# Gated hyper-connection FFN, projection, selective scan and second FFN in float32

A Trainium2 kernel in raw Bass, and a series of changes to it. Each change is traced through the code, then its result is given.

The kernel runs four programs in turn: an FFN with stream mixing, a projection, a selective scan and the FFN again, joined by the DRAM scratch tensors `x1`, `normed`, `projected` and `x2`. In the FFN the vector engine computes row statistics into `m.row`, the scalar engine normalises the rows, and the tensor engine transposes each group of 512 rows through the PSUM list `tp` and forms 24 logits per token. `weights_of` turns the logits into mixing coefficients in `m5` and `h_post`, GPSIMD expands them into block matrices, and matmuls through `xp`, `yp` and `op` produce the mixed rows that the scalar engine stores. Every engine has its own instruction stream, and counting semaphores order them. Several semaphores start with a credit from `sem_inc` that stands for buffers free at the start.

## The inputs

The reference program's inputs, by name, type and shape:

~~~text
L0_attn_x: float32 [2, 2048, 2048]
L0_attn_A_log: float32 [2048, 16]
L0_attn_D: float32 [2048]
L0_attn_x_proj_w: float32 [96, 2048]
L0_attn_dt_proj_w: float32 [2048, 64]
L0_attn_dt_proj_b: float32 [2048]
L0_ffn_W_res: float32 [16, 2048]
L0_ffn_W_pre: float32 [4, 2048]
L0_ffn_W_post: float32 [4, 2048]
L0_ffn_H_res_base: float32 [4, 4]
L0_ffn_H_pre_base: float32 [4]
L0_ffn_H_post_base: float32 [4]
L0_ffn_gate: float32 [1]
L0_ffn_W_branch: float32 [512, 512]
~~~

## The kernel

This version passes the check below. Parts that the changes do not touch are left out, as marked.

~~~python
from contextlib import ExitStack
import concourse.bass as bass
from concourse import mybir
F32 = mybir.dt.float32
ALU = mybir.AluOpType
ACT = mybir.ActivationFunctionType
AX = mybir.AxisListType
P = 128
BATCH, SEQ, D = 2, 2048, 2048
TOKENS = BATCH * SEQ
STREAMS = 4
W = D // STREAMS
KB = W // P
DT = D // P
TPR = P // STREAMS
Q = 4
GT = Q * TPR
G = 8
R = G * Q
BLOCKS = TOKENS // (G * GT)
GH = 2 * G
HALVES = TOKENS // (GH * GT)
RING = 4
S = 16
RANK = 64
NP = RANK + 2 * S
NL = 24
T = 512
CHUNKS = TOKENS // T
CPB = SEQ // T
LN_EPS = 1e-5
RMS_EPS = 1.1920929e-07
TAU_INV = 10.0
ITERS_PER_ABSORB = 7
ABSORBS = 7
ASKS = 6 + 2 * ABSORBS
STEPS = 22 + (6 * ITERS_PER_ABSORB - 1) * ABSORBS
EXP_AND_LN = "natural_log_exp_and_others"
ONE, TWO = 1, 2
C_IDENT = 0
C_HALF = C_IDENT + P
C_SEL = C_HALF + 8
C_STREAM = C_SEL + Q * P
C_TOKEN = C_STREAM + STREAMS
C_COLS = C_TOKEN + TPR
class Memory:
    def __init__(self, nc, ctx, tag):
        self.nc, self.ctx, self.tag = nc, ctx, tag
    def sb(self, name, shape):
        return self.ctx.enter_context(self.nc.sbuf_tensor(f"{self.tag}_{name}", shape, F32))
    def ps(self, name, shape):
        return self.ctx.enter_context(self.nc.psum_tensor(f"{self.tag}_{name}", shape, F32))
def signals(nc, ctx, tag, names, pairs=("stored",)):
    s = {n: ctx.enter_context(nc.semaphore(f"{tag}_{n}")) for n in names}
    for n in pairs:
        s[n] = [ctx.enter_context(nc.semaphore(f"{tag}_{n}{h}")) for h in range(2)]
    return s
class Chain:
    def __init__(self, eng, sem, base):
        self.eng, self.sem, self.base, self.steps = eng, sem, base, 0
    def done(self, ins):
        ins.then_inc(self.sem, 1)
        self.steps += 1
    def wait(self):
        self.eng.wait_ge(self.sem, self.base + self.steps)
    def then(self, ins):
        self.done(ins)
        self.wait()
def bcast(ap, shape):
    return ap.broadcast_to(shape)
def row_statistics(nc, e, m, s, rows, b, rms):
    V = nc.vector
# ... lines 73 to 116 left out
    for k in range(n):
        ins = V.transpose(m.rowt[:, k, :], m.tokx[:, 8 * k:8 * k + 8, :].rearrange("p t j -> p (t j)"))
        c.then(ins) if k == n - 1 else c.done(ins)
    V.tensor_copy(m.row[:, 0:n, bass.ds(b * R, R)], m.rowt[:, 0:n, :]).then_inc(s["row"], 1)
    assert c.steps == (28 if rms else 20), c.steps
def normalise(nc, m, tile, r):
    return nc.scalar.activation(tile, tile, ACT.Identity, scale=m.row[:, 1, bass.ds(r, 1)],
                                bias=m.row[:, 2, bass.ds(r, 1)])
def load_groups(sp, s, rows, src):
    for h in range(2):
        sp.sem_inc(s["loaded"][h], 16)
    def load(n, h):
        sp.wait_ge(s["loaded"][h], (n // 2 + 1) * 16)
        sp.dma_start(rows[:, bass.ds((n % (2 * G)) * Q, Q), :],
                     rows_of(src, n)).then_inc(s["loaded"][h], 16)
# ... lines 132 to 134 left out
    with sp.Fori(G, BLOCKS * G // 2, 1) as i:
        for h in range(2):
            sp.wait_ge(s["tp_full"], (i * 2 + h - 2 * G + 1) * KB)
            load(i * 2 + h, h)
def rows_of(x, n):
    return x[bass.ts(n, Q * P), :].rearrange("(q p) c -> p q c", p=P)
# ... lines 141 to 153 left out
def pool_roots(nc, e, m, s, b, rms):
    e.wait_ge(s["ve"], (b * 2 if rms else b) + 1)
    nc.gpsimd.tensor_tensor(m.pow1[:, :], m.ve[:, :], m.minus_half, ALU.pow).then_inc(s["pow"], 1)
    if rms:
        e.wait_ge(s["ve"], b * 2 + 2)
        nc.gpsimd.tensor_tensor(m.pow2[:, :], m.msq[:, :], m.minus_half, ALU.pow).then_inc(s["pow"], 1)
def ffn_program(nc, tag, s, src, dst, consts, w_logit, base, gate, w_branch):
    with ExitStack() as ctx:
        m = Memory(nc, ctx, tag)
        V, A, PE, POOL = nc.vector, nc.scalar, nc.tensor, nc.gpsimd
# ... lines 164 to 172 left out
        xT = ring[:, 0:2 * Q, :].rearrange("p (h a) (b t) -> p h (a b) t", h=2, t=GT)
        wl = m.sb("wl", [P, DT, NL])
        wb = m.sb("wb", [P, KB, W])
        base_b = m.sb("base_b", [P, NL])
        gate_b, ge, gs, g_half, i_half = (
            m.sb(n, [P, 1]) for n in ("gate_b", "ge", "gs", "g_half", "i_half"))
        lg = m.sb("lg", [P, HALVES * GH, NL])
        z, pr, tmp = (m.sb(n, [P, GH, 16]) for n in ("z", "pr", "tmp"))
        uv, luv = (m.sb(n, [P, 2, GH, 4]) for n in ("uv", "luv"))
        sm = m.sb("sm", [P, GH, 4])
        hp = m.sb("hp", [P, 2 * GH, 4])
        hpm = m.sb("hpm", [P, 2 * GH])
        h5 = m.sb("h5", [P, GH, 5, 4])
        h_post = m.sb("h_post", [P, HALVES * GH, 4])
        rep = m.sb("rep", [P, GH * 5, 4])
        m5 = m.sb("m5", [P, Q, HALVES * GH, 5])
        dsc = m.sb("dsc", [P, GH * Q])
        dm = m.sb("dm", [P, Q, GH, 4])
        mix_blk = m.sb("mix_blk", [P, 2, Q, TPR, 4])
        pre_blk = m.sb("pre_blk", [P, 2, Q, TPR])
        post_blk = m.sb("post_blk", [P, 2, Q * TPR, 4])
        xpT = m.sb("xpT", [P, KB * GT])
        y_sb = m.sb("y_sb", [P, 2, W])
        lp = m.ps("lp", [P, NL])
        rp = m.ps("rp", [P, GH * 20])
        xp = m.ps("xp", [P, W])
        yp = m.ps("yp", [P, W])
        op = [m.ps(f"op{i}", [P, W]) for i in range(2)]
        tp = [m.ps("tp0", [P, W]), m.ps("tp1", [P, W]), xp, yp]
        block = ctx.enter_context(nc.Block())
        @block.sync
        def _(sp):
            sp.dma_start(const[:, :], consts).then_inc(s["const"], 16)
            sp.dma_start(wl[:, :, :], w_logit).then_inc(s["weights"], 16)
            sp.dma_start(wb[:, :, :], w_branch).then_inc(s["weights"], 16)
            sp.dma_start(base_b[:, :], base.partition_broadcast(P)).then_inc(s["weights"], 16)
            sp.dma_start(gate_b[:, :], gate.partition_broadcast(P)).then_inc(s["weights"], 16)
            load_groups(sp, s, xh, src)
            def load_again(n, h):
                sp.wait_ge(s["again"][h], (n // 2 + 1) * 16)
                sp.dma_start(ring[:, bass.ds((n % RING) * Q, Q), :],
                             rows_of(src, n)).then_inc(s["again"][h], 16)
            for h in range(2):
                sp.sem_inc(s["again"][h], 16)
            sp.wait_ge(s["logits"], TWO + HALVES * GH)
            for n in range(RING):
                load_again(n, n % 2)
            with sp.Fori(RING // 2, GH // 2, 1) as i:
                for h in range(2):
                    sp.wait_ge(s["stored"][h], (i - RING // 2) * 16 + 32)
                    load_again(i * 2 + h, h)
        def slot_rows(n):
            return (ring, (n % RING) * Q) if n < GH else (xh, (n - GH) * Q)
        @block.gpsimd
        def _(pool):
            pool.wait_ge(s["const"], 16)
            with pool.Fori(0, BLOCKS, 1) as b:
                pool_roots(nc, pool, m, s, b, True)
            def build_pre(n, h, half):
                pool.wait_ge(s["coef"], half + 1)
                pool.wait_ge(s["xp_full"], n + 1)
                POOL.tensor_tensor(
                    pre_blk[:, h, :, :], bcast(token_mask.unsqueeze(1), [P, Q, TPR]),
                    bcast(m5[:, :, bass.ds(n, 1), 4], [P, Q, TPR]), ALU.mult).then_inc(s["pre_blk"], 1)
            def build_mix(n, h):
                pool.wait_ge(s["blk_free"], n + 1)
                for q in range(Q):
                    POOL.tensor_tensor(
                        mix_blk[:, h, q, :, :], bcast(token_mask.unsqueeze(2), [P, TPR, 4]),
                        bcast(m5[:, q, bass.ds(n, 1), 0:4], [P, TPR, 4]),
                        ALU.mult).then_inc(s["mix_blk"], 1)
                POOL.tensor_tensor(
                    post_blk[:, h, :, :], bcast(ident.unsqueeze(2), [P, P, 4]),
                    bcast(h_post[:, bass.ds(n, 1), :], [P, P, 4]), ALU.mult).then_inc(s["post_blk"], 1)
            build_pre(0, 0, 0)
            for half in range(HALVES):
                with pool.Fori(half * GH // 2, (half + 1) * GH // 2 - 1, 1) as i:
                    for h in range(2):
                        build_pre(i * 2 + h + 1, 1 - h, half)
                        build_mix(i * 2 + h, h)
                end = (half + 1) * GH
                build_pre(end - 1, 1, half)
                build_mix(end - 2, 0)
                build_mix(end - 1, 1)
                if half + 1 < HALVES:
                    build_pre(end, 0, half + 1)
        @block.tensor
        def _(pe):
            pe.wait_ge(s["const"], 16)
            pe.wait_ge(s["weights"], 64)
            pe.sem_inc(s["logits"], TWO)
            pe.sem_inc(s["xp_full"], TWO)
            pe.sem_inc(s["y_full"], ONE)
            def logits(half):
                for g in range(GH + 1):
                    n = half * GH + g
                    if g < GH:
                        pe.wait_ge(s["norm"], n * Q + Q)
                        for k in range(KB):
                            pe.wait_ge(s["xT_in"], n * KB + k + 1)
                            for q in range(Q):
                                mm = PE.transpose(tp[k][:, q * P:(q + 1) * P],
                                                  xh[:, g * Q + q, k * P:(k + 1) * P], ident)
                            mm.then_inc(s["tp_full"], 1)
                    if g >= 1:
                        pe.wait_ge(s["xT_in"], KB + n * KB)
                        pe.wait_ge(s["lg_in"], n)
                        for d in range(DT):
                            mm = PE.matmul(lp[:, :], xT[:, (g - 1) % 2, d, :], wl[:, d, :],
                                           start=(d == 0), stop=(d == DT - 1))
                        mm.then_inc(s["logits"], 1)
            def coefficients_to_rows(half):
                pe.wait_ge(s["h5"], half + 1)
                for q in range(Q):
                    pe.wait_ge(s["rp_free"], half * Q + q + 1)
                    PE.matmul(rp[:, :], sel[:, q, :], h5[:, :, :, :].rearrange("p g i j -> p (g i j)"),
                              start=True, stop=True).then_inc(s["rp_full"], 1)
            def mix(half):
                def pre_mix(n):
                    rows, r = slot_rows(n)
                    if half == 0:
                        pe.wait_ge(s["norm_again"], n * Q + Q)
                    pe.wait_ge(s["pre_blk"], n + 1)
                    pe.wait_ge(s["xpT_in"], n + 1)
                    for k in range(KB):
                        for q in range(Q):
                            mm = PE.matmul(xp[:, k * GT + q * TPR:k * GT + (q + 1) * TPR],
                                           rows[:, r + q, k * P:(k + 1) * P], pre_blk[:, n % 2, q, :],
                                           start=True, stop=True)
                    mm.then_inc(s["xp_full"], 1)
                def branch(n):
                    pe.wait_ge(s["xpT_in"], ONE + n + 1)
                    pe.wait_ge(s["y_in"], n + 1)
                    for k in range(KB):
                        mm = PE.matmul(yp[:, :], xpT[:, k * GT:(k + 1) * GT], wb[:, k, :],
                                       start=(k == 0), stop=(k == KB - 1))
                    mm.then_inc(s["y_full"], 1)
                def mix_rows(n, q):
                    rows, r = slot_rows(n)
# ... lines 312 to 316 left out
                    PE.matmul(op[q % 2][:, :], mix_blk[:, n % 2, q, :, :].rearrange("p t i -> p (t i)"),
                              rows[:, r + q, :], start=True, stop=False)
                    PE.matmul(op[q % 2][:, :], post_blk[:, n % 2, q * TPR:(q + 1) * TPR, :]
                              .rearrange("p t i -> p (t i)"), y_sb[:, n % 2, :],
                              start=False, stop=True).then_inc(s["o_full"], 1)
# ... lines 322 to 325 left out
                    if n + 1 < end:
                        pre_mix(n + 1)
                    mix_rows(n, 0)
                    mix_rows(n, 1)
                    if n + 1 < end:
                        branch(n + 1)
                    mix_rows(n, 2)
                    mix_rows(n, 3)
            for half in range(HALVES):
                logits(half)
            for half in range(HALVES):
                coefficients_to_rows(half)
                mix(half)
        @block.scalar
        def _(act):
            act.preload_act_table_set(EXP_AND_LN)
            act.wait_ge(s["weights"], 64)
            A.activation(ge[:, :], gate_b[:, :], ACT.Exp, scale=-1.0).then_inc(s["gate"], 1)
            act.sem_inc(s["xT_in"], KB)
            act.sem_inc(s["lg_in"], ONE)
            act.sem_inc(s["xpT_in"], ONE)
            act.sem_inc(s["y_in"], ONE)
            act.sem_inc(s["o_out"], TWO)
            act.sem_inc(s["blk_free"], TWO)
            act.sem_inc(s["stored"][0], 16)
            act.sem_inc(s["stored"][1], 16)
            def transposed(n, h):
                act.wait_ge(s["logits"], n + 1)
                for k in range(KB):
                    act.wait_ge(s["tp_full"], n * KB + k + 1)
                    A.activation(xT[:, h, k::KB, :],
                                 tp[k][:, :].rearrange("p (n j) -> p j n", j=STREAMS),
                                 ACT.Copy).then_inc(s["xT_in"], 1)
            def logits_in(n):
                act.wait_ge(s["logits"], TWO + n + 1)
                A.activation(lg[:, bass.ds(n, 1), :], lp[:, :].unsqueeze(1), ACT.Copy).then_inc(s["lg_in"], 1)
            def normalise_group(n):
                act.wait_ge(s["row"], n // G + 1)
                for q in range(Q):
                    normalise(nc, m, xh[:, bass.ds((n % GH) * Q + q, 1), :], n * Q + q).then_inc(s["norm"], 1)
            def pair(n, first=False, begin=False, end=False):
                if begin:
                    normalise_group(n)
                    normalise_group(n + 1)
                if not end:
                    normalise_group(n + 2)
                transposed(n, 0)
                if not first:
                    logits_in(n - 1)
                if not end:
                    normalise_group(n + 3)
                transposed(n + 1, 1)
                logits_in(n)
            def normalise_again(n, h):
                act.wait_ge(s["again"][h], 16 + (n // 2 + 1) * 16)
                for q in range(Q):
                    normalise(nc, m, ring[:, bass.ds((n % RING) * Q + q, 1), :],
                              n * Q + q).then_inc(s["norm_again"], 1)
# ... lines 384 to 390 left out
            def absorb_functions(half, a):
                act.wait_ge(s["ask"], half * ASKS + 6 + a * 2 + 1)
                A.activation(luv[:, :, :, :], uv[:, :, :, :], ACT.Ln).then_inc(s["given"], 1)
                act.wait_ge(s["ask"], half * ASKS + 6 + a * 2 + 2)
                A.activation(pr[:, :, :], z[:, :, :], ACT.Exp).then_inc(s["given"], 1)
            def pre_mixed(n):
                act.wait_ge(s["xp_full"], TWO + n + 1)
                act.wait_ge(s["y_full"], n + 1)
                A.activation(xpT[:, :], xp[:, :], ACT.Copy).then_inc(s["xpT_in"], 1)
            def branched(n, h):
                act.wait_ge(s["y_full"], ONE + n + 1)
                A.activation(y_sb[:, h, :], yp[:, :], ACT.Copy).then_inc(s["y_in"], 1)
            def mixed(n, h, half, last=False, ahead=True):
                rows, r = (ring, (n % RING) * Q) if half == 0 else (xh, (n - GH) * Q)
# ... lines 405 to 408 left out
                for q in range(Q):
# ... lines 410 to 412 left out
                    A.activation(rows[:, bass.ds(r + q, 1), :], op[q % 2][:, :].unsqueeze(1), ACT.Identity,
                                 bias=m.row[:, 0, bass.ds(n * Q + q, 1)]).then_inc(s["o_out"], 1)
                act.sem_inc(s["blk_free"], 1)
                act.wait_ge(s["o_out"], TWO + n * Q + Q)
                act.wait_ge(s["stored"][h], (n // 2 + 1) * 16)
                act.dma_start(rows_of(dst, n), rows[:, bass.ds(r, Q), :]).then_inc(s["stored"][h], 16)
# ... lines 419 to 457 left out
        def _(dve):
# ... lines 459 to 461 left out
            c0 = Chain(dve, s["setup"], 0)
            dve.wait_ge(s["gate"], 1)
            c0.then(V.tensor_scalar(gs[:, :], ge[:, :], 1.0, None, ALU.add))
            c0.then(V.reciprocal(ge[:, :], gs[:, :]))
# ... lines 466 to 468 left out
            def by_row(t):
                return t[:, :, :].rearrange("p g (i j) -> p g i j", i=4)
            def by_col(t):
                return t[:, :, :].rearrange("p g (i j) -> p g j i", i=4)
            def over(v):
                return bcast(v.unsqueeze(3), g4)
            def weights_of(half):
# ... lines 476 to 478 left out
                def ask(ins):
                    nonlocal asked
                    ins.then_inc(s["ask"], 1)
                    asked += 1
                    dve.wait_ge(s["given"], half * ASKS + asked)
# ... lines 484 to 530 left out
                        absorb(a)
                else:
                    with dve.Fori(0, ABSORBS, 1) as a:
                        absorb(a)
                c.steps += (6 * ITERS_PER_ABSORB - 1) * ABSORBS
                dve.wait_ge(s["given"], half * ASKS + ASKS)
                c.done(V.tensor_copy(h5[:, :, 4, :], hv[:, :, 0, :]))
                c.done(V.tensor_scalar(h_post[:, groups, :], hv[:, :, 1, :], 0.5, None, ALU.mult))
                V.tensor_scalar(h5[:, :, 0:4, :].rearrange("p g i j -> p g (i j)"), pr[:, :, :],
                                g_half[:, 0:1], None, ALU.mult).then_inc(s["h5"], 1)
                for q in range(Q):
                    dve.wait_ge(s["rp_full"], half * Q + q + 1)
                    c.then(V.tensor_tensor(rep[:, :, :], rp[:, :].rearrange("p (n j) -> p n j", j=4),
                                           bcast(stream_mask.unsqueeze(1), [P, GH * 5, 4]), ALU.mult))
                    dve.sem_inc(s["rp_free"], 1)
                    c.then(V.tensor_reduce(m5[:, q, groups, :].rearrange("p g i -> p (g i)"),
                                           rep[:, :, :], AX.X, ALU.add))
                mh = m5[:, :, groups, :]
                ms = m.row[:, 3, half * GH * Q:(half + 1) * GH * Q]
                std = m.row[:, 4, half * GH * Q:(half + 1) * GH * Q]
                c.then(V.tensor_tensor(mh, mh, bcast(
                    ms.rearrange("p (g q) -> p q g", q=Q).unsqueeze(3), [P, Q, GH, 5]), ALU.mult))
                c.then(V.scalar_tensor_tensor(dsc[:, :], ms, i_half[:, 0:1], std, ALU.mult, ALU.add))
                c.then(V.tensor_tensor(dm[:, :, :, :],
                                       bcast(dsc[:, :].rearrange("p (g q) -> p q g", q=Q).unsqueeze(3), [P, Q, GH, 4]),
                                       bcast(stream_mask.unsqueeze(1).unsqueeze(1), [P, Q, GH, 4]), ALU.mult))
                mx = m5[:, :, groups, 0:4]
                V.tensor_tensor(mx, mx, dm[:, :, :, :], ALU.add).then_inc(s["coef"], 1)
                assert asked == 5 and c.steps == STEPS, (asked, c.steps)
            with dve.Fori(0, BLOCKS - 1, 1) as b:
                row_statistics(nc, dve, m, s, xh, b, True)
            for half in range(HALVES):
                weights_of(half)
FFN_SIGNALS = ["const", "weights", "coef", "blk_free", "pre_blk", "mix_blk", "post_blk", "norm", "norm_again",
               "tp_full", "xT_in", "logits", "lg_in", "h5", "rp_free", "rp_full", "xp_full", "xpT_in",
               "y_full", "y_in", "o_full", "o_out", "gate", "ask", "given", "setup", "sink",
               "bn", "stat", "ve", "pow", "row"]
def project_program(nc, tag, s, src, normed, projected, consts, w_proj):
    with ExitStack() as ctx:
        m = Memory(nc, ctx, tag)
        V, A, PE = nc.vector, nc.scalar, nc.tensor
# ... lines 572 to 577 left out
        CG = T // GT
# ... lines 579 to 583 left out
        FOUR = len(tp)
        @block.sync
        def _(sp):
            sp.dma_start(const[:, :], consts[:, 0:C_SEL]).then_inc(s["const"], 16)
            sp.dma_start(wp[:, :, :], w_proj).then_inc(s["weights"], 16)
            load_groups(sp, s, xh, src)
        @block.gpsimd
        def _(pool):
            pool.wait_ge(s["const"], 16)
            with pool.Fori(0, BLOCKS, 1) as b:
                pool_roots(nc, pool, m, s, b, False)
        @block.vector
        def _(dve):
            dve.wait_ge(s["const"], 16)
            with dve.Fori(0, BLOCKS, 1) as b:
                row_statistics(nc, dve, m, s, xh, b, False)
        @block.tensor
        def _(pe):
            pe.wait_ge(s["const"], 16)
            pe.wait_ge(s["weights"], 16)
            for b in range(BLOCKS):
                for g in range(G):
                    n = b * G + g
                    pe.wait_ge(s["norm"], n * Q + Q)
                    for k in range(KB):
                        pe.wait_ge(s["xT_in"], n * KB + k + 1)
                        for q in range(Q):
                            mm = PE.transpose(tp[k][:, q * P:(q + 1) * P],
                                              xh[:, (b % 2) * R + g * Q + q, k * P:(k + 1) * P], ident)
                        mm.then_inc(s["tp_full"], 1)
                    if g % CG == CG - 1:
                        c = n // CG
                        pe.wait_ge(s["xT_in"], FOUR + (n + 1) * KB)
                        pe.wait_ge(s["proj_in"], c + 1)
                        for d in range(DT):
                            mm = PE.matmul(pp[c % 2][:, :], wp[:, d, :], xT[:, d, c % 2, :],
                                           start=(d == 0), stop=(d == DT - 1))
                        mm.then_inc(s["proj_full"], 1)
        @block.scalar
        def _(act):
            act.sem_inc(s["xT_in"], FOUR)
            act.sem_inc(s["proj_in"], TWO)
            act.sem_inc(s["stored"][0], 16)
            act.sem_inc(s["stored"][0], 16)
            act.sem_inc(s["stored"][1], 16)
            def normalise_group(n):
                act.wait_ge(s["row"], n // G + 1)
                for q in range(Q):
                    normalise(nc, m, xh[:, bass.ds((n % (2 * G)) * Q + q, 1), :],
                              n * Q + q).then_inc(s["norm"], 1)
            with act.Fori(0, BLOCKS, 1) as b:
                normalise_group(b * G)
                normalise_group(b * G + 1)
                for h in range(2):
                    c = b * 2 + h
                    for g in range(CG):
                        n = c * CG + g
                        if h * CG + g + 2 < G:
                            normalise_group(n + 2)
                        for k in range(KB):
                            act.wait_ge(s["tp_full"], n * KB + k + 1)
                            if g == 0 and k == 0:
                                act.wait_ge(s["stored"][0], (c + 1) * 16)
                                act.wait_ge(s["proj_in"], c + 1)
                            A.activation(xT[:, k::KB, h, g * GT:(g + 1) * GT],
                                         tp[k][:, :].rearrange("p (n j) -> p j n", j=STREAMS),
                                         ACT.Copy).then_inc(s["xT_in"], 1)
                    act.wait_ge(s["xT_in"], FOUR + (c + 1) * CG * KB)
                    act.dma_start(normed[bass.ts(c, DT * P), :].rearrange("(d p) t -> p d t", p=P),
                                  xT[:, :, h, :]).then_inc(s["stored"][0], 16)
                    act.wait_ge(s["proj_full"], c + 1)
                    act.wait_ge(s["stored"][1], (c + 1) * 16)
                    A.activation(proj[:, :], pp[h][:, :], ACT.Copy).then_inc(s["proj_in"], 1)
                    act.wait_ge(s["proj_in"], TWO + c + 1)
                    act.dma_start(projected[:, bass.ts(c, T)], proj[:, :]).then_inc(s["stored"][1], 16)
            act.wait_ge(s["stored"][0], 32 + 16 * CHUNKS)
            act.wait_ge(s["stored"][1], 16 + 16 * CHUNKS)
PROJECT_SIGNALS = ["const", "weights", "norm", "tp_full", "xT_in", "proj_full", "proj_in",
                   "bn", "stat", "ve", "pow", "row"]
C_CHAN = S + 2
HSLOTS = 8
GSLOTS = 4
ASLOTS = 3
K = CHUNKS * DT
def scan_program(nc, tag, s, x_in, normed, projected, x_out, consts, channels, w_dt, keep):
    with ExitStack() as ctx:
        m = Memory(nc, ctx, tag)
        V, A, PE, POOL = nc.vector, nc.scalar, nc.tensor, nc.gpsimd
        ident = m.sb("ident", [P, P])
        keep_sb = m.sb("keep", [P, K])
        bc = m.sb("bc", [P, 2, 2 * S, T])
        dt_in = m.sb("dt_in", [RANK, 2, T])
        xn = m.sb("xn", [P, 2, T])
        x_blk = m.sb("x_blk", [P, 2, T // P, P])
        chan = m.sb("chan", [P, 2, C_CHAN])
        wdt = m.sb("wdt", [RANK, 2, P])
        neg_a = m.sb("neg_a", [P, 2, S])
        mag, ex, rl, ln1p = (m.sb(n, [P, T]) for n in ("mag", "ex", "rl", "ln1p"))
        neg_dt = m.sb("neg_dt", [P, 2, T])
        diag_d = m.sb("diag_d", [P, 2, P])
        h_last = m.sb("h_last", [P, DT, S])
        h_first = m.sb("h_first", [P, 2, S])
        bx = m.sb("bx", [P, ASLOTS, T])
# ... lines 687 to 689 left out
        o_sb = m.sb("o_sb", [P, 2, T // P, P])
        decay = [m.ps(f"decay{i}", [P, T]) for i in range(ASLOTS)]
        u = m.ps("u", [P, T])
        acc = [m.ps(f"acc{i}", [P, T]) for i in range(2)]
# ... lines 694 to 698 left out
        def token_block(x, k):
            return x[bass.ds((k // DT) * T, T), bass.ds((k % DT) * P, P)].rearrange("(a p) c -> p a c", p=P)
        def reuse(n):
            return ASLOTS if n == 0 else 1
        @block.sync
        def _(sp):
            def load(k, h):
                sp.wait_ge(s["diag"], k + 1)
                sp.dma_start(chan[:, h, :], channels[bass.ts(k % DT, P), :]).then_inc(s["params"][h], 16)
                sp.dma_start(wdt[:, h, :], w_dt[bass.ts(k % DT, RANK), :]).then_inc(s["params"][h], 16)
                sp.wait_ge(s["skip"], k + 1)
                sp.dma_start(xn[:, h, :], normed[bass.ts(k, P), :]).then_inc(s["xn"][h], 16)
                sp.wait_ge(s["turned"], k + 1)
                sp.dma_start(x_blk[:, h, :, :], token_block(x_tok, k)).then_inc(s["x_blk"][h], 16)
            def load_chunk(c):
                sp.dma_start(dt_in[:, bass.ds(c % 2, 1), :],
                             projected[0:RANK, bass.ts(c, T)].unsqueeze(1)).then_inc(s["chunk"], 16)
                sp.dma_start(bc[:, bass.ds(c % 2, 1), :, :],
                             projected[RANK:NP, bass.ts(c, T)].unsqueeze(0).partition_broadcast(P)
                             ).then_inc(s["chunk"], 16)
            sp.dma_start(ident[:, :], consts[:, C_IDENT:C_IDENT + P]).then_inc(s["const"], 16)
            sp.dma_start(keep_sb[:, :], keep).then_inc(s["const"], 16)
            load_chunk(0)
            with sp.Fori(0, CHUNKS - 1, 1) as c:
                for h in range(2):
                    load(c * DT + h, h)
                sp.wait_ge(s["chunk"], c * 32 + 32)
                sp.wait_ge(s["scaled"], HSLOTS + c * DT * S)
                load_chunk(c + 1)
                with sp.Fori(1, DT // 2, 1) as i:
                    for h in range(2):
                        load(c * DT + i * 2 + h, h)
            with sp.Fori(0, DT // 2, 1) as i:
                for h in range(2):
                    load((CHUNKS - 1) * DT + i * 2 + h, h)
        @block.scalar
        def _(act):
            act.preload_act_table_set(EXP_AND_LN)
            act.sem_inc(s["dt_read"], ONE)
            act.sem_inc(s["y_in"], ONE)
            act.sem_inc(s["turned_in"], ONE)
            act.sem_inc(s["stored"][0], 16)
            act.sem_inc(s["stored"][1], 16)
            def softplus(k, h):
                act.wait_ge(s["params"][h], (k // 2) * 32 + 32)
                A.activation(neg_a[:, h, :], chan[:, h, 0:S], ACT.Exp).then_inc(s["neg_a"], 1)
                act.wait_ge(s["dt_raw"], k + 1)
                A.activation(mag[:, :], dt_raw[:, :], ACT.Abs, bias=chan[:, h, S + 1:S + 2]).then_inc(s["soft"], 1)
                act.wait_ge(s["neg_dt"], k + 1)
                A.activation(rl[:, :], dt_raw[:, :], ACT.Relu, bias=chan[:, h, S + 1:S + 2]).then_inc(s["dt_read"], 1)
                act.wait_ge(s["soft"], k * 3 + 1)
                A.activation(ex[:, :], mag[:, :], ACT.Exp, scale=-1.0).then_inc(s["soft"], 1)
                act.wait_ge(s["soft"], k * 3 + 2)
                A.activation(ln1p[:, :], ex[:, :], ACT.Ln, bias=1.0).then_inc(s["soft"], 1)
            def step(k, h, first=False, last=False):
                act.wait_ge(s["neg_a"], k + 1)
                act.wait_ge(s["neg_dt"], ONE + k + 1)
                for n in range(S):
                    U = k * S + n
                    act.wait_ge(s["scan"], U + reuse(n))
                    A.activation(decay[n % ASLOTS][:, :], neg_dt[:, h, :], ACT.Exp,
                                 scale=neg_a[:, h, n:n + 1]).then_inc(s["decay"], 1)
                    if n == 6 and not first:
                        copy_sum(k - 1, 1 - h)
                    if n == 9 and not last:
                        softplus(k + 1, 1 - h)
                    if n == 12 and not first:
                        copy_turned(k - 1, 1 - h)
            def copy_sum(k, h):
                act.wait_ge(s["summed"], GSLOTS + (k + 1) * S)
                act.wait_ge(s["turned"], TWO + k)
                A.activation(y_sb[:, :], acc[h][:, :], ACT.Copy).then_inc(s["y_in"], 1)
            def copy_turned(k, h):
                act.wait_ge(s["turned"], TWO + k + 1)
                act.wait_ge(s["stored"][h], (k // 2) * 16 + 16)
                A.activation(o_sb[:, h, :, :].rearrange("p a c -> p (a c)"), turned[:, :],
                             ACT.Copy).then_inc(s["turned_in"], 1)
                act.wait_ge(s["turned_in"], ONE + k + 1)
                act.dma_start(token_block(out_tok, k), o_sb[:, h, :, :]).then_inc(s["stored"][h], 16)
            softplus(0, 0)
            step(0, 0, first=True)
            with act.Fori(0, (K - 2) // 2, 1) as i:
                step(i * 2 + 1, 1)
                step(i * 2 + 2, 0)
            step(K - 1, 1, last=True)
            copy_sum(K - 1, 1)
            copy_turned(K - 1, 1)
            for h in range(2):
                act.wait_ge(s["stored"][h], 16 + 16 * K // 2)
        @block.vector
        def _(dve):
# ... lines 790 to 808 left out
            def step(k, h, first=False, last=False):
                slot = (k // DT) % 2
                def make_input(n):
                    U = k * S + n
                    dve.wait_ge(s["scan"], U + reuse(n))
                    V.tensor_tensor(bx[:, n % ASLOTS, :], u[:, :], bc[:, bass.ds(slot, 1), n, :]
                                    .rearrange("p a t -> p (a t)"), ALU.mult).then_inc(s["bx"], 1)
                def scan(n):
                    U = k * S + n
# ... lines 818 to 824 left out
                    V.tensor_tensor_scan(hs[:, n % HSLOTS, :], decay[n % ASLOTS][:, :], bx[:, n % ASLOTS, :],
                                         h_first[:, h, n:n + 1], ALU.mult, ALU.add).then_inc(s["scan"], 1)
                def save(k, half):
                    dve.wait_ge(s["scan"], ASLOTS + k * S + (half + 1) * HSLOTS)
                    V.tensor_scalar(h_last[:, bass.ds(k % DT, 1), half * HSLOTS:(half + 1) * HSLOTS],
                                    hs[:, :, T - 1].unsqueeze(1), 1.0, None, ALU.mult).then_inc(s["state"], 1)
                dve.wait_ge(s["chunk"], (k // DT) * 32 + 32)
                dve.wait_ge(s["u"], k + 1)
                make_input(0)
# ... lines 834 to 857 left out
        def _(pool):
            pool.sem_inc(s["scaled"], HSLOTS)
            with pool.Fori(0, K // 2, 1) as i:
                for h in range(2):
                    k = i * 2 + h
                    for n in range(S):
                        U = k * S + n
                        pool.wait_ge(s["summed"], U + 1)
                        pool.wait_ge(s["scan"], ASLOTS + U + 1)
                        POOL.tensor_tensor(ch[:, n % GSLOTS, :], hs[:, n % HSLOTS, :],
                                           bc[:, bass.ds((k // DT) % 2, 1), S + n, :]
                                           .rearrange("p a t -> p (a t)"), ALU.mult).then_inc(s["scaled"], 1)
        @block.tensor
        def _(pe):
            pe.sem_inc(s["summed"], GSLOTS)
            pe.sem_inc(s["turned"], TWO)
            pe.sem_inc(s["skip"], TWO)
            pe.wait_ge(s["const"], 32)
            def raw_dt(k, h):
                pe.wait_ge(s["params"][h], (k // 2) * 32 + 32)
                pe.wait_ge(s["chunk"], (k // DT) * 32 + 32)
                pe.wait_ge(s["dt_read"], k + 1)
                PE.matmul(dt_raw[:, :], wdt[:, h, :], dt_in[:, bass.ds((k // DT) % 2, 1), :]
                          .rearrange("p a t -> p (a t)"), start=True, stop=True).then_inc(s["dt_raw"], 1)
            def turn(k, h):
                pe.wait_ge(s["turned_in"], k + 1)
                pe.wait_ge(s["y_in"], ONE + k + 1)
                pe.wait_ge(s["x_blk"][h], (k // 2) * 16 + 16)
                PE.matmul(turned[:, :], ident[:, :], x_blk[:, h, :, :].rearrange("p a c -> p (a c)"),
                          start=True, stop=False)
                for a in range(T // P):
                    mm = PE.matmul(turned[:, a * P:(a + 1) * P], y_sb[:, a * P:(a + 1) * P], ident[:, :],
                                   start=False, stop=(a == T // P - 1))
                mm.then_inc(s["turned"], 1)
            def step(k, h, first=False, last=False):
                pe.wait_ge(s["diag"], TWO + k + 1)
                pe.wait_ge(s["u"], k + 1)
                pe.wait_ge(s["xn"][h], (k // 2) * 16 + 16)
                if not first:
                    pe.wait_ge(s["y_in"], k)
                PE.matmul(acc[h][:, :], diag_d[:, h, :], xn[:, h, :], start=True,
                          stop=False).then_inc(s["skip"], 1)
                for n in range(S):
                    pe.wait_ge(s["scaled"], HSLOTS + k * S + n + 1)
                    mm = PE.matmul(acc[h][:, :], ident[:, :], ch[:, n % GSLOTS, :],
                                   start=False, stop=(n == S - 1))
                    mm.then_inc(s["summed"], 1)
                    if n == 2 and not last:
                        raw_dt(k + 1, 1 - h)
                    if n == 5 and not first:
                        turn(k - 1, 1 - h)
            raw_dt(0, 0)
            step(0, 0, first=True)
            with pe.Fori(0, (K - 2) // 2, 1) as i:
                step(i * 2 + 1, 1)
                step(i * 2 + 2, 0)
            step(K - 1, 1, last=True)
            turn(K - 1, 1)
SCAN_SIGNALS = ["const", "chunk", "turned", "dt_read", "y_in", "turned_in", "neg_a", "dt_raw", "soft",
                "neg_dt", "scan", "decay", "state", "first", "skip", "diag", "bx", "u", "scaled", "summed"]
def build(nc, x, w_logit, base, gate, w_branch, w_proj, channels, w_dt, consts, keep, out):
    def scratch(name, shape):
        return nc.dram_tensor(name, shape, F32, kind="Internal").ap()
    x1, x2 = (scratch(n, [TOKENS * STREAMS, W]) for n in ("x1", "x2"))
    normed = scratch("normed", [K * P, T])
    projected = scratch("projected", [NP, TOKENS])
    with ExitStack() as ctx:
        ffn1, ffn2 = (signals(nc, ctx, n, FFN_SIGNALS, ("stored", "loaded", "again")) for n in ("ffn1", "ffn2"))
        project = signals(nc, ctx, "project", PROJECT_SIGNALS, ("stored", "loaded"))
        scan = signals(nc, ctx, "scan", SCAN_SIGNALS, ("stored", "params", "xn", "x_blk"))
        ffn_program(nc, "ffn1", ffn1, x, x1, consts, w_logit, base, gate, w_branch)
        project_program(nc, "project", project, x1, normed, projected, consts, w_proj)
        scan_program(nc, "scan", scan, x1, normed, projected, x2, consts, channels, w_dt, keep)
        ffn_program(nc, "ffn2", ffn2, x2, out, consts, w_logit, base, gate, w_branch)
def constants():
    import numpy as np
    p = np.arange(P)
    c = np.zeros((P, C_COLS), np.float32)
    c[:, C_IDENT:C_IDENT + P] = p[:, None] == p[None, :]
    for q in range(Q):
        c[:, C_SEL + q * P:C_SEL + (q + 1) * P] = p[:, None] == q * TPR + p[None, :] // STREAMS
    c[:, C_STREAM:C_STREAM + STREAMS] = p[:, None] % STREAMS == np.arange(STREAMS)
    c[:, C_TOKEN:C_TOKEN + TPR] = p[:, None] // STREAMS == np.arange(TPR)
    c[:, C_HALF:C_SEL] = -0.5
    keep = np.ones((P, K), np.float32)
    keep[:, np.arange(K) // DT % CPB == 0] = 0.0
    return c, keep
def kernel(L0_attn_x, L0_attn_A_log, L0_attn_D, L0_attn_x_proj_w, L0_attn_dt_proj_w, L0_attn_dt_proj_b,
           L0_ffn_W_res, L0_ffn_W_pre, L0_ffn_W_post, L0_ffn_H_res_base, L0_ffn_H_pre_base,
           L0_ffn_H_post_base, L0_ffn_gate, L0_ffn_W_branch):
    import numpy as np
    import concourse.bacc as bacc
    from concourse.bass_utils import run_bass_kernel_spmd
    def tiles(w):
        return np.ascontiguousarray(w.T.reshape(-1, P, w.shape[0]).transpose(1, 0, 2))
    consts, keep = constants()
    arrays = {
        "x": np.ascontiguousarray(L0_attn_x).reshape(TOKENS * STREAMS, W),
        "w_logit": tiles(np.concatenate([L0_ffn_W_res, L0_ffn_W_pre, L0_ffn_W_post])),
        "base": np.concatenate([np.asarray(L0_ffn_H_res_base).reshape(-1), L0_ffn_H_pre_base, L0_ffn_H_post_base]),
# ... lines 958 to 968 left out
    aps = {n: nc.dram_tensor(f"{n}_dram", a.shape, F32, kind="ExternalInput").ap() for n, a in arrays.items()}
    out = nc.dram_tensor("out_dram", [TOKENS * STREAMS, W], F32, kind="ExternalOutput").ap()
# ... lines 971 to 974 left out
~~~

## The check

Each version is built for the chip and then run in the instruction-level simulator with its race detector on. The run must end, and the outputs must be finite and agree with the reference within bounds. A version can fail by a data race (a PSUM bank conflict among them), a semaphore race, a deadlock, NaN or inf, wrong values, a read of memory that it has not written, or a refusal by the build. The simulator fills memory that was never written with NaN and refuses most reads of bytes that still belong to an earlier tile.

## Change 1, to the kernel above

~~~diff
--- before.py
+++ after.py
@@ -193,12 +193,12 @@
         post_blk = m.sb("post_blk", [P, 2, Q * TPR, 4])
         xpT = m.sb("xpT", [P, KB * GT])
         y_sb = m.sb("y_sb", [P, 2, W])
+        tp = [m.ps(f"tp{i}", [P, W]) for i in range(2)]
         lp = m.ps("lp", [P, NL])
         rp = m.ps("rp", [P, GH * 20])
         xp = m.ps("xp", [P, W])
         yp = m.ps("yp", [P, W])
         op = [m.ps(f"op{i}", [P, W]) for i in range(2)]
-        tp = [m.ps("tp0", [P, W]), m.ps("tp1", [P, W]), xp, yp]
         block = ctx.enter_context(nc.Block())
         @block.sync
         def _(sp):
@@ -271,11 +271,11 @@
                         for k in range(KB):
                             pe.wait_ge(s["xT_in"], n * KB + k + 1)
                             for q in range(Q):
-                                mm = PE.transpose(tp[k][:, q * P:(q + 1) * P],
+                                mm = PE.transpose(tp[k % 2][:, q * P:(q + 1) * P],
                                                   xh[:, g * Q + q, k * P:(k + 1) * P], ident)
                             mm.then_inc(s["tp_full"], 1)
                     if g >= 1:
-                        pe.wait_ge(s["xT_in"], KB + n * KB)
+                        pe.wait_ge(s["xT_in"], TWO + n * KB)
                         pe.wait_ge(s["lg_in"], n)
                         for d in range(DT):
                             mm = PE.matmul(lp[:, :], xT[:, (g - 1) % 2, d, :], wl[:, d, :],
@@ -341,7 +341,7 @@
             act.preload_act_table_set(EXP_AND_LN)
             act.wait_ge(s["weights"], 64)
             A.activation(ge[:, :], gate_b[:, :], ACT.Exp, scale=-1.0).then_inc(s["gate"], 1)
-            act.sem_inc(s["xT_in"], KB)
+            act.sem_inc(s["xT_in"], TWO)
             act.sem_inc(s["lg_in"], ONE)
             act.sem_inc(s["xpT_in"], ONE)
             act.sem_inc(s["y_in"], ONE)
@@ -354,7 +354,7 @@
                 for k in range(KB):
                     act.wait_ge(s["tp_full"], n * KB + k + 1)
                     A.activation(xT[:, h, k::KB, :],
-                                 tp[k][:, :].rearrange("p (n j) -> p j n", j=STREAMS),
+                                 tp[k % 2][:, :].rearrange("p (n j) -> p j n", j=STREAMS),
                                  ACT.Copy).then_inc(s["xT_in"], 1)
             def logits_in(n):
                 act.wait_ge(s["logits"], TWO + n + 1)
~~~

The change gives the transposes two PSUM banks `tp`, indexed by `k % 2` and separate from `xp` and `yp`, and lowers the starting credit of `xT_in` from `KB` to `TWO`. Two things are to be checked: whether each `tp` bank is copied out before a later transpose overwrites it, and whether the wait `TWO + n * KB` covers every copy into `xT` that the logits matmuls read.

`KB` is 4. Number the transpose batches `j = n * KB + k`. Since 4 is even, `k % 2` equals `j % 2`, so batch `j` writes the bank of batch `j - 2`, and `transposed` reads `tp[k % 2]` for the same `k`. PE first waits for `xT_in` at `j + 1`; 2 of that is credit, so `j - 1` copies, numbers 0 to `j - 2`, have finished. Each copy waits for `tp_full` at `j + 1`, raised by its batch's last transpose. The Trainium skill's page "PSUM — Partial Sum Buffer" gives ScalarE a strict FIFO and has matmuls complete in program order. Each bank is thus copied after its own batch and before the next.

In pass `g` the logits matmuls read group `n - 1`. `TWO + n * KB` less the credit is `4n` copies, all four of groups 0 to `n - 1`; for `n` = 16 that is 66 and 64. The slot is not refilled early: `transposed(n + 1, ...)` waits for `logits` at `n + 2`, which with credit 2 means the matmuls of group `n - 1` are done.

Verdict: it passes the check.

Result: the version passed the check.

## Change 2, to the kernel above

~~~diff
--- before.py
+++ after.py
@@ -275,7 +275,7 @@
                                                   xh[:, g * Q + q, k * P:(k + 1) * P], ident)
                             mm.then_inc(s["tp_full"], 1)
                     if g >= 1:
-                        pe.wait_ge(s["xT_in"], KB + n * KB)
+                        pe.wait_ge(s["xT_in"], TWO + n * KB)
                         pe.wait_ge(s["lg_in"], n)
                         for d in range(DT):
                             mm = PE.matmul(lp[:, :], xT[:, (g - 1) % 2, d, :], wl[:, d, :],
~~~

The change lowers the `xT_in` count that the tensor engine awaits before the logits matmuls from `KB + n * KB` to `TWO + n * KB`, while the starting credit stays `KB`. Two things are to be checked: whether in passes with `g < GH` all copies of group `n - 1` into `xT` precede those matmuls, and whether the same holds in the pass `g == GH`.

In a pass with `g < GH` the `k` loop runs before the changed line, and its last iteration waits for `xT_in` at `n * KB + 3 + 1`. With `KB` = 4 that is `4n + 4`, the same number as the old `KB + n * KB`. Less the credit of 4 it means `4n` finished copies, which are all copies of groups 0 to `n - 1`. The lower wait of `4n + 2` follows a stricter one on the same count.

In pass `g == GH` there are no transposes, and `4n + 2` alone covers `4n - 2` copies, two short. The next line, `pe.wait_ge(s["lg_in"], n)`, decides. Less the credit `ONE` it needs `logits_in(0)` to `logits_in(n - 2)`; for `n` = 16 the last is `logits_in(14)`. The matmuls read slot 15 % 2 = 1, and `pair` issues `transposed(n + 1, 1)` just ahead of `logits_in(n)`. ScalarE's queue is a strict FIFO by the Trainium skill's page "PSUM — Partial Sum Buffer", so `transposed(15, 1)` precedes `logits_in(14)`. For `n` = 32 the pair is group 31 and `logits_in(30)`. Every copy precedes its matmuls.

Verdict: it passes the check.

Result: the version passed the check.

## Change 3, on top of change 2

~~~diff
--- before.py
+++ after.py
@@ -271,7 +271,7 @@
                         for k in range(KB):
                             pe.wait_ge(s["xT_in"], n * KB + k + 1)
                             for q in range(Q):
-                                mm = PE.transpose(tp[k][:, q * P:(q + 1) * P],
+                                mm = PE.transpose(tp[k % 2][:, q * P:(q + 1) * P],
                                                   xh[:, g * Q + q, k * P:(k + 1) * P], ident)
                             mm.then_inc(s["tp_full"], 1)
                     if g >= 1:
~~~

The change makes the tensor engine write its transposes to `tp[k % 2]` instead of `tp[k]`, and leaves `transposed` and the `xT_in` credit as they are. Two things are to be checked: whether `transposed` reads for each `k` the bank that the transposes of that `k` wrote, and whether the credit `KB` on `xT_in` keeps a bank from being overwritten before its copy.

PE now writes `k` = 0 and 2 to `tp[0]`, and `k` = 1 and 3 to `tp[1]`. `transposed` still reads `tp[k][:, :]`, and `tp[2]` and `tp[3]` are `xp` and `yp`. For `k` = 2 and 3 it therefore copies banks that no transpose wrote; PE first writes `xp` in `pre_mix`, after `logits` for both halves. This is a second fault, met after the one below, since ACT copies `k` = 0 before `k` = 2.

`act.sem_inc(s["xT_in"], KB)` gives a credit of 4. For group 0 PE waits for `xT_in` at 1, 2, 3 and 4, all met by the credit alone, so all sixteen transposes go out without any copy. ACT's copy for `k` = 0 waits for `logits` at 1, which the credit `TWO` meets, and for `tp_full` at 1, which follows the first four transposes. The transposes of `k` = 2 write the same `tp[0]`, and no wait orders them against that read. The Trainium skill's page "PSUM — Partial Sum Buffer" makes a PE write and a ScalarE read of one bank and quadrant at the same time a collision. This is a data race on `tp[0]`, harmful on the chip too.

Verdict: it fails with a data race.

Result: the version failed with a data race.

~~~text
PsumBankConflict: PSUM bank conflict (core 0): Activation READ(ffn1_tp0) and the earlier PE WRITE(ffn1_tp0) both use PSUM bank 6, partitions 0-31, and nothing orders them: the earlier instruction is PE instruction #12 and engine Activation is only synchronized with PE instructions through #4. Two engines may not access one 2048-byte PSUM bank within the same 32-partition quadrant at the same time, reads included and whether or not their bytes overlap (here partitions 0-127 on PE and 0-127 on Activation): the bank is one single-ported RAM per partition and the hardware does not arbitrate. On trn2 the NEFF runs to completion and NRT reports TRAINIUM_NC_ERROR_TYPE_PSUM_COLLISION (NRT_EXEC_COMPLETED_WITH_ERR, code 1004), a colliding read can return corrupted data and a colliding Activation or DVE write is mostly dropped; measured for every pairing of a PE write, an Activation read or write and a DVE read or write in one block, clean across quadrants and across banks. Order the two with a semaphore wait, or put them on different banks. (neuron-cc's scheduler fences such pairs, in a pass concourse does not run; Tile serializes the accesses to each PSUM bank.)
[cut]
~~~
